# A change to a kernel

A Trainium2 kernel in Tile. Each change is traced through the code before it is run; then its result is given, and at the end why.

## The inputs

From the reference program:

~~~python
kernel_name = 'mk_hybrid_d1_jaxref_r8_c8e238'
~~~

The reference program's inputs, by name, type and shape:

~~~text
L0_attn_a_x: float32 [4, 512, 256]
L0_attn_a_W_Q: float32 [16, 256, 128]
L0_attn_a_W_K: float32 [16, 256, 128]
L0_attn_a_W_V: float32 [16, 256, 128]
L0_attn_a_W_O: float32 [16, 128, 256]
L0_attn_a_b_Q: float32 [16, 128]
L0_attn_a_b_K: float32 [16, 128]
L0_attn_a_b_V: float32 [16, 128]
L0_attn_a_b_O: float32 [256]
L0_attn_b_Wqa: float32 [256, 64]
L0_attn_b_Wqb: float32 [64, 3072]
L0_attn_b_Wkva: float32 [256, 128]
L0_attn_b_Wkvb: float32 [64, 4096]
L0_attn_b_Wout: float32 [2048, 256]
L0_ffn_conv_w: float32 [256, 2]
L0_ffn_Wq: float32 [256, 128]
L0_ffn_Wk: float32 [256, 128]
L0_ffn_Wv: float32 [256, 256]
L0_ffn_Wg: float32 [256, 256]
L0_ffn_router_w: float32 [16, 16, 2]
L0_ffn_Wout: float32 [256, 256]
~~~

## The kernel

This version passes the check below. Parts that the changes do not touch are left out, as marked.

~~~python
import math
from contextlib import ExitStack
import numpy as np
import concourse.bass as bass
import concourse.tile as tile
from concourse import mybir
from concourse._compat import with_exitstack
from concourse.masks import make_causal_mask, make_identity
F32 = mybir.dt.float32
AF = mybir.ActivationFunctionType
ALU = mybir.AluOpType
AX = mybir.AxisListType
PSUM = bass.MemoryType.PSUM
P = 128
B, S, D = 4, 512, 256
NT = S // P
DC = D // P
H = 16
DH = 128
RANK = 64
NOPE, ROPE, VDIM = 128, 64, 128
QHEAD = NOPE + ROPE
HDK, HDV = 8, 16
DK, DV = 128, 256
NIN = 2 * DK + 2 * DV + H
EPS = 1e-5
MASK = -1e30
@with_exitstack
def network(ctx: ExitStack, tc: tile.TileContext, ins: dict, out: bass.AP):
    nc = tc.nc
    const = ctx.enter_context(tc.tile_pool(name="const", bufs=1))
    xpool = ctx.enter_context(tc.tile_pool(name="x", bufs=1))
    xtpool = ctx.enter_context(tc.tile_pool(name="xT", bufs=6))
    lnpool = ctx.enter_context(tc.tile_pool(name="ln", bufs=2))
    psum = ctx.enter_context(tc.tile_pool(name="psum", bufs=1, space=PSUM))
    def ps_sc():
        return psum.tile([P, 512], F32, tag="sc", name="ps_sc", bufs=3)
    def ps_tp():
        return psum.tile([P, 512], F32, tag="tp", name="ps_tp", bufs=2)
    def ps_mm():
        return psum.tile([P, 512], F32, tag="mm", name="ps_mm", bufs=3)
    turn = [0]
    def evict(dst, src):
        turn[0] ^= 1
        if turn[0]:
            nc.vector.tensor_copy(dst, src)
        else:
            nc.scalar.copy(dst, src)
    x = [
        [xpool.tile([P, D], F32, tag=f"x{b}_{t}", name=f"x{b}_{t}") for t in range(NT)]
        for b in range(B)
    ]
    def load_x(b):
        for t in range(NT):
            nc.sync.dma_start(x[b][t], ins["x"][b, t * P : (t + 1) * P, :])
    load_x(0)
    ident = const.tile([P, P], F32, name="ident")
    make_identity(nc, ident)
    causal = const.tile([P, P], F32, name="causal")
    make_causal_mask(nc, causal, MASK)
    eps = const.tile([P, 1], F32, name="eps")
    nc.gpsimd.memset(eps, EPS)
    def layernorm_T(tiles, places):
        n = len(tiles)
        stats = lnpool.tile([P, n, 6], F32, name="stats")
        mv = lnpool.tile([P, n, 2], F32, name="mv")
        for i, xt in enumerate(tiles):
            nc.vector.bn_stats(stats[:, i, :], xt)
            nc.vector.bn_aggr(mv[:, i, :], stats[:, i, :])
        std = lnpool.tile([P, n], F32, name="std")
        nc.scalar.activation(std, mv[:, :, 1], AF.Sqrt, bias=eps, scale=1.0)
        rstd = lnpool.tile([P, n], F32, name="rstd")
        nc.vector.reciprocal(rstd, std)
        for i, (xt, place) in enumerate(zip(tiles, places)):
            xn = lnpool.tile([P, D], F32, name="xn")
            nc.vector.tensor_scalar(
                xn, xt, mv[:, i, 0:1], rstd[:, i : i + 1], ALU.subtract, ALU.mult
            )
            pt = ps_tp()
            for c in range(DC):
                nc.tensor.transpose(pt[:, c * P : (c + 1) * P], xn[:, c * P : (c + 1) * P], ident)
            evict(place, pt[:, : DC * P].rearrange("p (c s) -> p c s", c=DC))
    def new_xT():
        return xtpool.tile([P, DC, S], F32, tag="xT", name="xT")
    def xT_of_batch(b):
        xT = new_xT()
        layernorm_T(x[b], [xT[:, :, t * P : (t + 1) * P] for t in range(NT)])
        return xT
    Q = 32
    NQ = P // Q
    NB = NT * (NT + 1) // 2
    first_block = [k * NT - k * (k - 1) // 2 for k in range(NT)]
    def attend_scores(pool, mask, kT, qT, between):
        pr = pool.tile([P, NT, S], F32, tag="probs", name="probs", bufs=2)
        nmax = pool.tile([P, NT], F32, tag="nmax", name="nmax", bufs=4)
        total = pool.tile([P, NT], F32, tag="total", name="total", bufs=4)
        for t in range(NT):
            n = (t + 1) * P
            ps = ps_sc()
            nc.tensor.matmul(
                ps[:, :n], lhsT=qT[:, t * P : (t + 1) * P], rhs=kT[:, :n], start=True, stop=True
            )
            nc.vector.tensor_tensor_reduce(
                ps[:, :n], ps[:, :n], mask[:, S - n :], -1.0, 3.0e38, ALU.add, ALU.min, nmax[:, t : t + 1]
            )
            nc.scalar.activation(
                pr[:, t, :n],
                ps[:, :n],
                AF.Exp,
                bias=nmax[:, t : t + 1],
                scale=-1.0,
                accum_out=total[:, t : t + 1],
            )
            between(t)
        inv = pool.tile([P, NT], F32, tag="inv", name="inv", bufs=4)
        nc.vector.reciprocal(inv, total)
        for t in range(NT):
            n = (t + 1) * P
            nc.gpsimd.tensor_scalar(pr[:, t, :n], pr[:, t, :n], inv[:, t : t + 1], 1.0, ALU.mult, ALU.mult)
        return pr
    def turn_squares(pr, sq, k):
        f, n = first_block[k], NT - k
        nc.vector.transpose(
            sq[:, :, f : f + n, :].rearrange("p j t b -> p t j b"),
            pr[:, k:, k * P : (k + 1) * P].rearrange("p t (j b) -> p t j b", b=Q),
        )
    def carry_squares(pT, sq):
        for i in range(NQ):
            for j in range(NQ):
                nc.sync.dma_start(pT[j * Q : (j + 1) * Q, i], sq[i * Q : (i + 1) * Q, j])
    def attend_values(pT, values):
        pz = ps_mm()
        z = pz.rearrange("p (i t b) -> p i t b", i=NQ, t=NT)
        for k in range(NT):
            f, n = first_block[k], NT - k
            nc.tensor.matmul(
                z[:, :, k:, :],
                lhsT=values[k],
                rhs=pT[:, :, f : f + n, :],
                start=(k == 0),
                stop=(k == NT - 1),
            )
        return pz
    def attention_full():
        HG = 4
        with tc.tile_pool(name="aw", bufs=1) as wp, tc.tile_pool(name="a", bufs=2) as ap:
            wq = [wp.tile([P, DC, HG * DH], F32, name=f"wq{g}", tag=f"wq{g}") for g in range(H // HG)]
            wk = [wp.tile([P, DC, HG * DH], F32, name=f"wk{g}", tag=f"wk{g}") for g in range(H // HG)]
            wv = [wp.tile([P, DC, HG * DH], F32, name=f"wv{g}", tag=f"wv{g}") for g in range(H // HG)]
            bias = wp.tile([P, 3, H], F32, name="bias")
            bo = wp.tile([P, D], F32, name="bo")
            wo = wp.tile([P, H, D], F32, name="wo")
            nc.sync.dma_start(bias, ins["a_b"])
            for g in range(H // HG):
                for w, name in ((wq, "a_wq"), (wk, "a_wk"), (wv, "a_wv")):
                    nc.sync.dma_start(w[g], ins[name][:, :, g * HG * DH : (g + 1) * HG * DH])
                if g == 0:
                    nc.sync.dma_start(bo, ins["a_bo"].partition_broadcast(P))
                    for b in range(1, B):
                        load_x(b)
            nc.sync.dma_start(wo, ins["a_wo"])
            mask = wp.tile([P, S], F32, name="mask_a")
            nc.gpsimd.memset(mask[:, : S - P], 0.0)
            nc.vector.tensor_copy(mask[:, S - P :], causal)
            scale = 1.0 / math.sqrt(DH)
            bq = wp.tile([P, H], F32, name="bq")
            nc.vector.tensor_scalar(bq, bias[:, 0, :], scale, None, ALU.mult)
            xTs = {}
            def start(b):
                xTs[b] = xT_of_batch(b)
                for t in range(NT):
                    nc.gpsimd.tensor_tensor(x[b][t], x[b][t], bo, ALU.add)
            start(0)
            start(1)
            values = {}
            def project(b, h):
                xT = xTs[b]
                g, j = divmod(h, HG)
                if j == 0:
                    v = ap.tile([P, NT, HG * DH], F32, tag="v", name="v")
                    for t in range(NT):
                        pv = ps_mm()
                        for c in range(DC):
                            nc.tensor.matmul(
                                pv,
                                lhsT=xT[:, c, t * P : (t + 1) * P],
                                rhs=wv[g][:, c, :],
                                start=(c == 0),
                                stop=(c == DC - 1),
                            )
                        evict(v[:, t, :], pv)
                    values[b, g] = v
                qT = ap.tile([P, S], F32, tag="qT", name="qT", bufs=2)
                kT = ap.tile([P, S], F32, tag="kT", name="kT", bufs=2)
                for w, dst in ((wq, qT), (wk, kT)):
                    ps = ps_mm()
                    for c in range(DC):
                        nc.tensor.matmul(
                            ps,
                            lhsT=w[g][:, c, j * DH : (j + 1) * DH],
                            rhs=xT[:, c, :],
                            start=(c == 0),
                            stop=(c == DC - 1),
                        )
                    if dst is qT:
                        nc.scalar.activation(qT, ps, AF.Identity, bias=bq[:, h : h + 1], scale=scale)
                    else:
                        nc.vector.tensor_scalar(kT, ps, bias[:, 1, h : h + 1], None, ALU.add)
                return qT, kT
            heads = {}
            def finish(b, h, pT):
                g, j = divmod(h, HG)
                v = values[b, g]
                pz = attend_values(pT, [v[:, k, j * DH : (j + 1) * DH] for k in range(NT)])
                zT = ap.tile([P, NT, NQ, Q], F32, tag="zT", name="zT", bufs=10)
                nc.vector.tensor_scalar(
                    zT.rearrange("p t i b -> p i t b"),
                    pz.rearrange("p (i t b) -> p i t b", i=NQ, t=NT),
                    bias[:, 2, h : h + 1],
                    None,
                    ALU.add,
                )
                heads[h] = zT
                if h % HO == HO - 1:
                    for t in range(NT):
                        po = ps_mm()
                        for i in range(h + 1 - HO, h + 1):
                            nc.tensor.matmul(
                                po[:, :D],
                                lhsT=heads[i][:, t].rearrange("p i b -> p (i b)"),
                                rhs=wo[:, i, :],
                                start=(i % HO == 0),
                                stop=(i == h),
                            )
                        nc.vector.tensor_tensor(x[b][t], x[b][t], po[:, :D], ALU.add)
                if h == H - 1:
                    done.append(xT_of_batch(b))
            HO = 8
            done = []
            units = [(b, h) for b in range(B) for h in range(H)]
            n = len(units)
            projected = {0: project(*units[0])}
            probs, turned = {}, {}
            for i in range(n + 2):
                if i + 1 < n:
                    projected[i + 1] = project(*units[i + 1])
                sq = None
                if 0 < i <= n:
                    sq = ap.tile([P, NQ, NB, Q], F32, tag="squares", name="squares", bufs=2)
                    last = probs.pop(i - 1)
                def between(k):
                    if sq is not None:
                        turn_squares(last, sq, k)
                if i < n:
                    qT, kT = projected.pop(i)
                    probs[i] = attend_scores(ap, mask, kT, qT, between)
                else:
                    for k in range(NT):
                        between(k)
                if sq is not None:
                    turned[i - 1] = ap.tile([P, NQ, NB, Q], F32, tag="probsT", name="probsT", bufs=3)
                    carry_squares(turned[i - 1], sq)
                if i > 1:
                    finish(*units[i - 2], turned.pop(i - 2))
                if i < n and units[i][1] == H // 2 and units[i][0] + 2 < B:
                    start(units[i][0] + 2)
        return done
    fw = {}
    def gated_weights():
        w_in = const.tile([P, DC, NIN], F32, name="w_in")
        nc.sync.dma_start(w_in[:, :, : NIN - H], ins["f_in"])
        w_out = const.tile([P, DC, D], F32, name="w_out")
        nc.sync.dma_start(w_out, ins["f_out"])
        conv = const.tile([P, DC, 2], F32, name="conv")
        nc.sync.dma_start(conv, ins["f_conv"])
        rot = const.tile([P, 2, B - 1, HDK // 2], F32, name="rot")
        nc.sync.dma_start(rot, ins["c_rot"].partition_broadcast(P))
        with tc.tile_pool(name="fprep", bufs=1) as pp:
            wvT = pp.tile([P, DC, D], F32, name="wvT")
            nc.sync.dma_start(wvT, ins["f_wvT"])
            rw = pp.tile([P, DC, 2], F32, name="rw")
            nc.sync.dma_start(rw, ins["f_router"])
            diff = pp.tile([P, DC], F32, name="diff")
            nc.vector.tensor_tensor(diff, rw[:, :, 0], rw[:, :, 1], ALU.subtract)
            per_head = pp.tile([P, DC, H], F32, name="per_head")
            nc.gpsimd.memset(per_head, 1.0)
            nc.gpsimd.affine_select(
                per_head, per_head, [[P, DC], [-HDV, H]], ALU.is_ge, 0.0, base=0, channel_multiplier=1
            )
            nc.gpsimd.affine_select(
                per_head, per_head, [[-P, DC], [HDV, H]], ALU.is_ge, 0.0, base=HDV - 1, channel_multiplier=-1
            )
            for c in range(DC):
                nc.vector.tensor_scalar(
                    per_head[:, c, :], per_head[:, c, :], diff[:, c : c + 1], None, ALU.mult
                )
            for d in range(DC):
                ps = ps_mm()
                for c in range(DC):
                    nc.tensor.matmul(
                        ps[:, :H],
                        lhsT=wvT[:, c, d * P : (d + 1) * P],
                        rhs=per_head[:, c, :],
                        start=(c == 0),
                        stop=(c == DC - 1),
                    )
                nc.vector.tensor_copy(w_in[:, d, NIN - H :], ps[:, :H])
        fw.update(w_in=w_in, w_out=w_out, conv=conv, rot=rot)
    def gated(xTs, after):
        w_in, w_out, conv, rot = fw["w_in"], fw["w_out"], fw["conv"], fw["rot"]
        with tc.tile_pool(name="f", bufs=2) as fp, tc.tile_pool(name="cx", bufs=B) as cp:
            cxs = []
            for l in range(B):
                cx = cp.tile([P, DC, S], F32, tag="cx", name="cx")
                for c in range(DC):
                    nc.vector.tensor_scalar(cx[:, c, :], xTs[l][:, c, :], conv[:, c, 1:2], None, ALU.mult)
                    if l:
                        nc.vector.scalar_tensor_tensor(
                            cx[:, c, :], xTs[l - 1][:, c, :], conv[:, c, 0:1], cx[:, c, :], ALU.mult, ALU.add
                        )
                nc.scalar.activation(cx, cx, AF.Silu)
                cxs.append(cx)
            def project(t):
                qkv = fp.tile([P, B, 512], F32, tag="qkv", name="qkv")
                gate = fp.tile([P, B, DV], F32, tag="gate", name="gate")
                dl = fp.tile([P, B, H], F32, tag="dl", name="dl")
                for l in range(B):
                    pa, pb = ps_sc(), ps_mm()
                    for ps, lo, hi in ((pa, 0, 512), (pb, 512, NIN)):
                        for c in range(DC):
                            nc.tensor.matmul(
                                ps[:, : hi - lo],
                                lhsT=cxs[l][:, c, t * P : (t + 1) * P],
                                rhs=w_in[:, c, lo:hi],
                                start=(c == 0),
                                stop=(c == DC - 1),
                            )
                    nc.scalar.activation(qkv[:, l, :DK], pa[:, :DK], AF.Silu)
                    nc.scalar.copy(qkv[:, l, DK:], pa[:, DK:])
                    nc.scalar.activation(gate[:, l, :], pb[:, :DV], AF.Silu)
                    nc.vector.tensor_copy(dl[:, l, :], pb[:, DV : DV + H])
                return qkv, gate, dl
            def rotate(qkv):
                n = B - 1
# ... lines 345 to 350 left out
                tmp = [fp.tile(part, F32, tag=f"rot{i}", name=f"rot{i}", bufs=1) for i in range(4)]
                for dst, a, b in ((0, lo, cos), (1, hi, sin), (2, hi, cos), (3, lo, sin)):
                    nc.gpsimd.tensor_tensor(tmp[dst], a, b, ALU.mult)
                nc.gpsimd.tensor_tensor(lo, tmp[0], tmp[1], ALU.subtract)
                nc.gpsimd.tensor_tensor(hi, tmp[2], tmp[3], ALU.add)
            first = [0, 4, 7, 9]
            NP = 10
            def weigh(dl):
                r = fp.tile([P, B, H], F32, tag="r", name="r")
                nc.vector.tensor_scalar(r, dl, -(2.0**-25), None, ALU.is_ge)
                e = fp.tile([P, NP, H], F32, tag="e", name="e")
                for m in range(B):
                    n = B - m
                    nc.vector.tensor_tensor(
                        e[:, first[m] : first[m] + n, :],
                        r[:, m:, :],
                        r[:, m : m + 1, :].to_broadcast([P, n, H]),
                        ALU.is_equal,
                    )
                count = fp.tile([P, B, H], F32, tag="count", name="count")
                nc.vector.tensor_copy(count, e[:, 0:B, :])
                for m in range(1, B):
                    nc.vector.tensor_tensor(
                        count[:, m:, :], count[:, m:, :], e[:, first[m] : first[m] + B - m, :], ALU.add
                    )
                score = fp.tile([P, B, H], F32, tag="score", name="score")
                nc.vector.scalar_tensor_tensor(score, dl, -1.0, dl, ALU.mult, ALU.max)
                nc.scalar.activation(score, score, AF.Sigmoid)
                coef = fp.tile([P, B, H], F32, tag="coef", name="coef")
                nc.vector.reciprocal(coef, count)
                nc.vector.scalar_tensor_tensor(coef, coef, HDK**-0.5, score, ALU.mult, ALU.mult)
                for m in range(B):
                    pair = e[:, first[m] : first[m] + B - m, :]
                    nc.vector.tensor_tensor(pair, pair, coef[:, m:, :], ALU.mult)
                return e
            def mix(qkv, gate, e):
                prod = fp.tile([P, NP, DK], F32, tag="prod", name="prod", bufs=1)
                for m in range(B):
                    n = B - m
                    nc.vector.tensor_tensor(
                        prod[:, first[m] : first[m] + n, :],
                        qkv[:, m:, :DK],
                        qkv[:, m : m + 1, DK : 2 * DK].to_broadcast([P, n, DK]),
                        ALU.mult,
                    )
                a = fp.tile([P, NP, H], F32, tag="a", name="a")
                nc.vector.tensor_reduce(
                    a, prod.rearrange("p n (h d) -> p n h d", d=HDK), AX.X, ALU.add
                )
                nc.vector.tensor_tensor(a, a, e, ALU.mult)
                o = fp.tile([P, B, DV], F32, tag="o", name="o")
                for m in range(B):
                    n = B - m
                    dst = o if m == 0 else fp.tile([P, n, DV], F32, tag="part", name="part")
                    nc.vector.tensor_tensor(
                        dst.rearrange("p n (h d) -> p n h d", d=HDV),
                        qkv[:, m : m + 1, 2 * DK :]
                        .rearrange("p n (h d) -> p n h d", d=HDV)
                        .to_broadcast([P, n, H, HDV]),
                        a[:, first[m] : first[m] + n, :].unsqueeze(3).to_broadcast([P, n, H, HDV]),
                        ALU.mult,
                    )
                    if m:
                        nc.vector.tensor_tensor(o[:, m:, :], o[:, m:, :], dst, ALU.add)
                og = o.rearrange("p l (h d) -> p (l h) d", d=HDV)
                mean = fp.tile([P, B * H], F32, tag="mean", name="mean")
                nc.vector.tensor_reduce(mean, og, AX.X, ALU.add)
                nc.vector.tensor_scalar(mean, mean, 1.0 / HDV, None, ALU.mult)
                nc.vector.tensor_tensor(
                    og, og, mean.unsqueeze(2).to_broadcast([P, B * H, HDV]), ALU.subtract
                )
                sq = fp.tile([P, B * H, HDV], F32, tag="sq", name="sq", bufs=1)
                nc.scalar.activation(sq, og, AF.Square)
                var = fp.tile([P, B * H], F32, tag="var", name="var")
                nc.vector.tensor_reduce(var, sq, AX.X, ALU.add)
                nc.scalar.activation(var, var, AF.Sqrt, bias=eps, scale=1.0 / HDV)
                rstd = fp.tile([P, B * H], F32, tag="hrstd", name="hrstd")
                nc.vector.reciprocal(rstd, var)
                nc.vector.tensor_tensor(
                    og, og, rstd.unsqueeze(2).to_broadcast([P, B * H, HDV]), ALU.mult
                )
                nc.gpsimd.tensor_tensor(o, o, gate, ALU.mult)
                return o
            def finish(t, o):
                for l in range(B):
                    pt = ps_tp()
                    for c in range(DC):
                        nc.tensor.transpose(
                            pt[:, c * P : (c + 1) * P], o[:, l, c * P : (c + 1) * P], ident
                        )
                    oT = fp.tile([P, DC * P], F32, tag="oT", name="oT")
                    nc.scalar.copy(oT, pt[:, : DC * P])
                    po = ps_mm()
                    for c in range(DC):
                        nc.tensor.matmul(
                            po[:, :D],
                            lhsT=oT[:, c * P : (c + 1) * P],
                            rhs=w_out[:, c, :],
                            start=(c == 0),
                            stop=(c == DC - 1),
                        )
                    nc.vector.tensor_tensor(x[l][t], x[l][t], po[:, :D], ALU.add)
                after(t)
            projected = project(0)
            for t in range(NT):
                qkv, gate, dl = projected
                if t + 1 < NT:
                    projected = project(t + 1)
                rotate(qkv)
                o = mix(qkv, gate, weigh(dl))
                finish(t, o)
    lw = {}
    OCT = H // 8
    def lowrank_weights(wp):
        wqa = wp.tile([P, DC, 2, RANK], F32, name="wqa")
        wkv = wp.tile([P, DC, 3, 2, RANK], F32, name="wkv")
        cos = wp.tile([P, S], F32, name="cos")
        sin = wp.tile([P, S], F32, name="sin")
# ... lines 469 to 476 left out
        wq = wp.tile([P, OCT, 4, 2, RANK], F32, name="wqb")
        wqx = wp.tile([P, OCT, 4, 2, RANK], F32, name="wqx")
        pe = ins["b_wqpe"].rearrange("r i (o s p) d -> r i o s p d", s=2, p=4)
        for o in range(OCT):
            for s in range(2):
                nc.sync.dma_start(wq[RANK:, o, :, s, :], pe[:, 0, o, 1 - s])
                for i in range(2):
                    nc.sync.dma_start(wqx[i * RANK : (i + 1) * RANK, o, :, s, :], pe[:, 1, o, 1 - s])
        mask = wp.tile([P, S], F32, name="mask")
        nc.gpsimd.memset(mask[:, : S - 32], 0.0)
        for h in range(4):
            nc.vector.tensor_copy(mask[h * 32 : (h + 1) * 32, S - 32 :], causal[:32, :32])
        wvo = wp.tile([P, H // 2, D], F32, name="wvo")
        with tc.tile_pool(name="bprep", bufs=1) as pp:
            wqT = pp.tile([P, H, RANK], F32, name="wqT")
            nc.sync.dma_start(wqT, ins["b_wqT"])
            wkT = pp.tile([P, H, RANK], F32, name="wkT")
            nc.sync.dma_start(wkT, ins["b_wkT"])
            wvT = pp.tile([P, H, 2, RANK], F32, name="wvT2")
            for i in range(2):
                nc.sync.dma_start(wvT[:, :, i, :], ins["b_wvT"])
            wout = pp.tile([P, H, D], F32, name="wout")
            nc.sync.dma_start(wout, ins["b_wout"])
            for o in range(OCT):
                ps = ps_mm()
                for h in range(8):
                    nc.tensor.matmul(
                        ps[:RANK, h * RANK : (h + 1) * RANK],
                        lhsT=wqT[:, o * 8 + h, :],
                        rhs=wkT[:, o * 8 + h, :],
                        start=True,
                        stop=True,
                    )
                evict(
                    wq[:RANK, o],
                    ps[:RANK, :].rearrange("r (s p k) -> r p s k", s=2, p=4),
                )
            for h in range(H):
                ps = ps_mm()
                nc.tensor.matmul(
                    ps[:, :D],
                    lhsT=wvT[:, h].rearrange("p i r -> p (i r)"),
                    rhs=wout[:, h, :],
                    start=True,
                    stop=True,
                )
                quad, i, j = h // 4, (h % 4) // 2, h % 2
                half = slice(i * RANK, (i + 1) * RANK)
                evict(wvo[half, 2 * quad + j, :], ps[half, :D])
        lw.update(wqa=wqa, wkv=wkv, cos=cos, sin=sin, wq=wq, wqx=wqx, wvo=wvo, mask=mask)
    def attention_lowrank(xTs):
        wqa, wkv, cos, sin, wq, wqx, wvo, mask = (
            lw[k] for k in ("wqa", "wkv", "cos", "sin", "wq", "wqx", "wvo", "mask")
        )
        cos, sin = (w.rearrange("p (i q) -> p i q", q=32) for w in (cos, sin))
        scale = 1.0 / math.sqrt(QHEAD)
        lower, upper = slice(0, RANK), slice(RANK, P)
        done = []
        with tc.tile_pool(name="b", bufs=2) as bp, tc.tile_pool(name="bone", bufs=1) as op:
            probs = [op.tile([P, 4, (t + 1) * P], F32, name=f"probs{t}") for t in range(NT)]
            for t in range(NT):
                for i in range(3):
                    nc.gpsimd.memset(probs[t][:, i, t * P + (i + 1) * 32 :], 0.0)
            probsT = [
                op.tile([P, 2 * (i + 1), 2, S], F32, name=f"probsT{i}") for i in range(NT // 2)
            ]
            def rotated(first, second, ps):
                rank, straight, partner = (
                    p.rearrange("p (i q) -> p i q", q=32) for p in ps
                )
                nc.scalar.copy(first[lower], rank[lower])
                nc.scalar.copy(second[upper], rank[upper])
                t1 = bp.tile([P, S // 32, 32], F32, tag="turn1", name="turn1")
                nc.vector.tensor_tensor(t1, straight, cos, ALU.mult)
                t2 = bp.tile([P, S // 32, 32], F32, tag="turn2", name="turn2")
                nc.vector.tensor_tensor(t2, partner, sin, ALU.mult)
                nc.gpsimd.tensor_tensor(second[lower], t1[lower], t2[lower], ALU.add)
                nc.gpsimd.tensor_tensor(first[upper], t1[upper], t2[upper], ALU.add)
            batches = {}
            def compress(b):
                xT = xTs[b]
                qa = bp.tile([P, S], F32, tag="qa", name="qa")
                ps = ps_mm()
                for c in range(DC):
                    nc.tensor.matmul(
                        ps,
                        lhsT=wqa[:, c].rearrange("p i r -> p (i r)"),
                        rhs=xT[:, c, :],
                        start=(c == 0),
                        stop=(c == DC - 1),
                    )
                nc.scalar.activation(qa, ps, AF.Copy, scale=scale)
                pk = [ps_mm() for _ in range(3)]
                for i in range(3):
                    for c in range(DC):
                        nc.tensor.matmul(
                            pk[i],
                            lhsT=wkv[:, c, i].rearrange("p i r -> p (i r)"),
                            rhs=xT[:, c, :],
                            start=(c == 0),
                            stop=(c == DC - 1),
                        )
                keys = [bp.tile([P, S], F32, tag=f"kT{s}", name=f"kTb{s}") for s in range(2)]
                rotated(*(k.rearrange("p (i q) -> p i q", q=32) for k in keys), pk)
                val = bp.tile([P, NT, RANK], F32, tag="val", name="val")
                pc = ps_mm()
                for t in range(NT):
                    for c in range(DC):
                        nc.tensor.matmul(
                            pc[:, t * RANK : (t + 1) * RANK],
                            lhsT=xT[:, c, t * P : (t + 1) * P],
                            rhs=wkv[:, c, 0, 0, :],
                            start=(c == 0),
# ... lines 590 to 594 left out
            def project(b, o, p):
                if (b, o) not in queries:
                    queries[b, o] = [
                        bp.tile([P, S // 32, 4, 32], F32, tag=f"qT{s}", name=f"qTb{s}") for s in range(2)
                    ]
                qa = batches[b][0]
                pq = [ps_mm() for _ in range(3)]
                for ps, w, half in (
                    (pq[0], wq, lower),
                    (pq[1], wq, upper),
                    (pq[2], wqx, upper if p % 2 else lower),
                ):
                    nc.tensor.matmul(
                        ps,
                        lhsT=w[half, o, p].rearrange("r s k -> r (s k)"),
                        rhs=qa[half, :],
                        start=True,
                        stop=True,
                    )
                q = queries[b, o]
                rotated(q[0][:, :, p, :], q[1][:, :, p, :], pq)
            def scores(b, o, s, t):
# ... lines 617 to 619 left out
                nmax = bp.tile([P, 4], F32, tag="nmax", name="nmax", bufs=4)
                total = bp.tile([P, 4], F32, tag="total", name="total", bufs=4)
# ... lines 622 to 644 left out
                inv = bp.tile([P, 4], F32, tag="inv", name="inv", bufs=4)
# ... lines 646 to 653 left out
            def finish(b, o, s, t):
                pair, block = divmod(t, 2)
                pT = probsT[pair]
                for k in range(t + 1):
                    pt = ps_tp()
                    for i in range(4):
                        nc.tensor.transpose(
                            pt.rearrange("p (h i q) -> p h i q", h=4, i=4)[:, :, i, :],
                            probs[t][:, i, k * P : (k + 1) * P],
                            ident,
                        )
                    count[0] += 1
                    if count[0] % 3:
                        nc.scalar.copy(pT[:, k, block, :], pt)
                    else:
                        nc.vector.tensor_copy(pT[:, k, block, :], pt)
                if block == 0:
                    return
                val = batches[b][2]
                pz = ps_mm()
                for k in range(t + 1):
                    first = 0 if k < t else 1
                    for i in range(2):
                        nc.tensor.matmul(
                            pz[i * RANK : (i + 1) * RANK, first * 256 :],
                            lhsT=val[:, k, :],
                            rhs=pT[:, k, first:, i * 256 : (i + 1) * 256],
                            start=(k == 0),
                            stop=(k == t),
                        )
                quad = 2 * o + s
                if pair == 0:
                    quads[quad] = bp.tile([P, NT, 2 * P], F32, tag="zT", name="zTb", bufs=5)
                evict(quads[quad][:, t - 1 : t + 1, :].rearrange("p b n -> p (b n)"), pz)
                if quad < H // 4 - 1 or pair == 0:
                    return
                for tt in range(NT):
                    po = ps_mm()
                    for i in range(H // 2):
                        nc.tensor.matmul(
                            po[:, :D],
                            lhsT=quads[i // 2][:, tt, (i % 2) * P : (i % 2 + 1) * P],
                            rhs=wvo[:, i, :],
                            start=(i == 0),
                            stop=(i == H // 2 - 1),
                        )
                    nc.vector.tensor_tensor(x[b][tt], x[b][tt], po[:, :D], ALU.add)
                done.append(xT_of_batch(b))
            LAG = 2
# ... lines 703 to 722 left out
    with tc.tile_pool(name="bw", bufs=1) as bw:
        lowrank_weights(bw)
        lowrank_in = []
        def norm_next(t):
            if t == 0:
                lowrank_in.extend(new_xT() for _ in range(B))
            layernorm_T(
                [x[b][t] for b in range(B)],
                [lowrank_in[b][:, :, t * P : (t + 1) * P] for b in range(B)],
            )
        gated(gated_in, norm_next)
        gated_in = attention_lowrank(lowrank_in)
    def store(t):
        for b in range(B):
            nc.sync.dma_start(out[b, t * P : (t + 1) * P, :], x[b][t])
    gated(gated_in, store)
def _constants():
    f = np.float32
    j = np.arange(ROPE // 2, dtype=f)
    theta = f(10000.0) ** (f(-2.0) * j / f(ROPE))
    ang = (np.arange(S, dtype=f)[None, :] * theta[:, None].astype(f)).astype(f)
    c, s = np.cos(ang).astype(f), np.sin(ang).astype(f)
    cos = np.concatenate([np.ones((RANK, S), f), c, c])
    sin = np.concatenate([np.zeros((RANK, S), f), -s, s])
    inv = f(1.0) / f(10000.0) ** (np.arange(0, HDK, 2, dtype=f) / f(HDK))
    ang = (np.arange(1, B, dtype=f)[:, None] * inv[None, :].astype(f)).astype(f)
    rot = np.stack([np.cos(ang), np.sin(ang)]).astype(f)
    return {"c_cos": cos, "c_sin": sin, "c_rot": rot}
def _layout(inp):
    def rows(w):
        return w.reshape(-1, P, w.shape[-1]).transpose(1, 0, 2)
    def a(name):
        return np.asarray(inp[name])
    def heads(w):
        return w.transpose(1, 0, 2).reshape(D, H * DH)
    wqb = a("L0_attn_b_Wqb").reshape(RANK, H, QHEAD)
# ... lines 759 to 764 left out
    wv = a("L0_ffn_Wv")
# ... lines 766 to 788 left out
def kernel(**inputs):
# ... lines 790 to 794 left out
    for name, v in laid.items():
        arrays[f"in_{name}_dram"] = v
        ins[name] = nc.dram_tensor(
            f"in_{name}_dram", v.shape, mybir.dt.from_np(v.dtype), kind="ExternalInput"
        ).ap()
    out = nc.dram_tensor("out_0_dram", (B, S, D), F32, kind="ExternalOutput").ap()
# ... lines 801 to 805 left out
~~~

## The check

Each version is built for the chip and then run in the instruction-level simulator with its race detector on. The run must end, and the outputs must be finite and agree with the reference within bounds. A version can fail by a data race, a semaphore race, a deadlock, NaN or inf, wrong values, a read of memory that it has not written, or a refusal by the build. The simulator fills memory that was never written with NaN and refuses most reads of bytes that still belong to an earlier tile. Tile gives a tile its slot at its first write; tiles of one tag take their slots in the order in which the code first writes them, while other ready work may be reordered; a deadlock over slots is found when the kernel is built. The race detector takes semaphore waits and drains, with what follows from them, as order. Queue order serves between TensorE's matmuls and transposes, except in the row-tile case below; on another engine it does not order a compute instruction's write after an earlier compute instruction's read, whatever the distance. It also counts as data races, when nothing orders them, two engines on one PSUM bank and 32-partition quadrant, reads included; two matmuls from different row tiles of one tiling mode into one bank and quadrant; and two Pool instructions in which different Q7 cores both read or both write the same 16 partitions, the cores being counted from each operand's start partition. A wait on an engine's compute instruction covers its earlier compute instructions. Most reads of SBUF or PSUM bytes last written under another tensor's name are refused, padding included.

## Change 1, to the kernel above

~~~diff
--- before.py
+++ after.py
@@ -60,7 +60,7 @@
     make_causal_mask(nc, causal, MASK)
     eps = const.tile([P, 1], F32, name="eps")
     nc.gpsimd.memset(eps, EPS)
-    def layernorm_T(tiles, places):
+    def normalise(tiles):
         n = len(tiles)
         stats = lnpool.tile([P, n, 6], F32, name="stats")
         mv = lnpool.tile([P, n, 2], F32, name="mv")
@@ -71,53 +71,34 @@
         nc.scalar.activation(std, mv[:, :, 1], AF.Sqrt, bias=eps, scale=1.0)
         rstd = lnpool.tile([P, n], F32, name="rstd")
         nc.vector.reciprocal(rstd, std)
-        for i, (xt, place) in enumerate(zip(tiles, places)):
-            xn = lnpool.tile([P, D], F32, name="xn")
+        normed = []
+        for i, xt in enumerate(tiles):
+            xn = lnpool.tile([P, D], F32, name="xn", bufs=4)
             nc.vector.tensor_scalar(
                 xn, xt, mv[:, i, 0:1], rstd[:, i : i + 1], ALU.subtract, ALU.mult
             )
+            normed.append(xn)
+        return normed
+    def transpose_in(normed, places):
+        for xn, place in zip(normed, places):
             pt = ps_tp()
             for c in range(DC):
                 nc.tensor.transpose(pt[:, c * P : (c + 1) * P], xn[:, c * P : (c + 1) * P], ident)
             evict(place, pt[:, : DC * P].rearrange("p (c s) -> p c s", c=DC))
+    def layernorm_T(tiles, places):
+        transpose_in(normalise(tiles), places)
+    def tiles_of(xT):
+        return [xT[:, :, t * P : (t + 1) * P] for t in range(NT)]
     def new_xT():
         return xtpool.tile([P, DC, S], F32, tag="xT", name="xT")
     def xT_of_batch(b):
         xT = new_xT()
-        layernorm_T(x[b], [xT[:, :, t * P : (t + 1) * P] for t in range(NT)])
+        layernorm_T(x[b], tiles_of(xT))
         return xT
     Q = 32
     NQ = P // Q
     NB = NT * (NT + 1) // 2
     first_block = [k * NT - k * (k - 1) // 2 for k in range(NT)]
-    def attend_scores(pool, mask, kT, qT, between):
-        pr = pool.tile([P, NT, S], F32, tag="probs", name="probs", bufs=2)
-        nmax = pool.tile([P, NT], F32, tag="nmax", name="nmax", bufs=4)
-        total = pool.tile([P, NT], F32, tag="total", name="total", bufs=4)
-        for t in range(NT):
-            n = (t + 1) * P
-            ps = ps_sc()
-            nc.tensor.matmul(
-                ps[:, :n], lhsT=qT[:, t * P : (t + 1) * P], rhs=kT[:, :n], start=True, stop=True
-            )
-            nc.vector.tensor_tensor_reduce(
-                ps[:, :n], ps[:, :n], mask[:, S - n :], -1.0, 3.0e38, ALU.add, ALU.min, nmax[:, t : t + 1]
-            )
-            nc.scalar.activation(
-                pr[:, t, :n],
-                ps[:, :n],
-                AF.Exp,
-                bias=nmax[:, t : t + 1],
-                scale=-1.0,
-                accum_out=total[:, t : t + 1],
-            )
-            between(t)
-        inv = pool.tile([P, NT], F32, tag="inv", name="inv", bufs=4)
-        nc.vector.reciprocal(inv, total)
-        for t in range(NT):
-            n = (t + 1) * P
-            nc.gpsimd.tensor_scalar(pr[:, t, :n], pr[:, t, :n], inv[:, t : t + 1], 1.0, ALU.mult, ALU.mult)
-        return pr
     def turn_squares(pr, sq, k):
         f, n = first_block[k], NT - k
         nc.vector.transpose(
@@ -165,105 +146,163 @@
             scale = 1.0 / math.sqrt(DH)
             bq = wp.tile([P, H], F32, name="bq")
             nc.vector.tensor_scalar(bq, bias[:, 0, :], scale, None, ALU.mult)
-            xTs = {}
-            def start(b):
-                xTs[b] = xT_of_batch(b)
+            xTs, normed = {}, {}
+            def take_bias(b):
                 for t in range(NT):
                     nc.gpsimd.tensor_tensor(x[b][t], x[b][t], bo, ALU.add)
-            start(0)
-            start(1)
-            values = {}
-            def project(b, h):
-                xT = xTs[b]
+            for b in range(2):
+                xTs[b] = xT_of_batch(b)
+                take_bias(b)
+            values, queries, keys, probs, squares, turned, zTs = {}, {}, {}, {}, {}, {}, {}
+            def project_values(u, t):
+                b, h = units[u]
+                if t == 0:
+                    values[u] = ap.tile([P, NT, HG * DH], F32, tag="v", name="v", bufs=3)
+                pv = ps_mm()
+                for c in range(DC):
+                    nc.tensor.matmul(
+                        pv,
+                        lhsT=xTs[b][:, c, t * P : (t + 1) * P],
+                        rhs=wv[h // HG][:, c, :],
+                        start=(c == 0),
+                        stop=(c == DC - 1),
+                    )
+                nc.scalar.copy(values[u][:, t, :], pv)
+            def project(u, w):
+                b, h = units[u]
                 g, j = divmod(h, HG)
-                if j == 0:
-                    v = ap.tile([P, NT, HG * DH], F32, tag="v", name="v")
-                    for t in range(NT):
-                        pv = ps_mm()
-                        for c in range(DC):
-                            nc.tensor.matmul(
-                                pv,
-                                lhsT=xT[:, c, t * P : (t + 1) * P],
-                                rhs=wv[g][:, c, :],
-                                start=(c == 0),
-                                stop=(c == DC - 1),
-                            )
-                        evict(v[:, t, :], pv)
-                    values[b, g] = v
-                qT = ap.tile([P, S], F32, tag="qT", name="qT", bufs=2)
-                kT = ap.tile([P, S], F32, tag="kT", name="kT", bufs=2)
-                for w, dst in ((wq, qT), (wk, kT)):
-                    ps = ps_mm()
-                    for c in range(DC):
-                        nc.tensor.matmul(
-                            ps,
-                            lhsT=w[g][:, c, j * DH : (j + 1) * DH],
-                            rhs=xT[:, c, :],
-                            start=(c == 0),
-                            stop=(c == DC - 1),
-                        )
-                    if dst is qT:
-                        nc.scalar.activation(qT, ps, AF.Identity, bias=bq[:, h : h + 1], scale=scale)
-                    else:
-                        nc.vector.tensor_scalar(kT, ps, bias[:, 1, h : h + 1], None, ALU.add)
-                return qT, kT
-            heads = {}
-            def finish(b, h, pT):
-                g, j = divmod(h, HG)
-                v = values[b, g]
-                pz = attend_values(pT, [v[:, k, j * DH : (j + 1) * DH] for k in range(NT)])
-                zT = ap.tile([P, NT, NQ, Q], F32, tag="zT", name="zT", bufs=10)
+                ps = ps_mm()
+                for c in range(DC):
+                    nc.tensor.matmul(
+                        ps,
+                        lhsT=w[g][:, c, j * DH : (j + 1) * DH],
+                        rhs=xTs[b][:, c, :],
+                        start=(c == 0),
+                        stop=(c == DC - 1),
+                    )
+                if w is wq:
+                    queries[u] = ap.tile([P, S], F32, tag="qT", name="qT", bufs=2)
+                    nc.scalar.activation(
+                        queries[u], ps, AF.Identity, bias=bq[:, h : h + 1], scale=scale
+                    )
+                else:
+                    keys[u] = ap.tile([P, S], F32, tag="kT", name="kT", bufs=2)
+                    nc.vector.tensor_scalar(keys[u], ps, bias[:, 1, h : h + 1], None, ALU.add)
+            def score(u, t):
+                if t == 0:
+                    pr = ap.tile([P, NT, S], F32, tag="probs", name="probs", bufs=2)
+                    nmax = ap.tile([P, NT], F32, tag="nmax", name="nmax", bufs=4)
+                    total = ap.tile([P, NT], F32, tag="total", name="total", bufs=4)
+                    probs[u] = pr, nmax, total
+                pr, nmax, total = probs[u]
+                n = (t + 1) * P
+                ps = ps_sc()
+                nc.tensor.matmul(
+                    ps[:, :n],
+                    lhsT=queries[u][:, t * P : (t + 1) * P],
+                    rhs=keys[u][:, :n],
+                    start=True,
+                    stop=True,
+                )
+                nc.vector.tensor_tensor_reduce(
+                    ps[:, :n], ps[:, :n], mask[:, S - n :], -1.0, 3.0e38, ALU.add, ALU.min, nmax[:, t : t + 1]
+                )
+                nc.scalar.activation(
+                    pr[:, t, :n],
+                    ps[:, :n],
+                    AF.Exp,
+                    bias=nmax[:, t : t + 1],
+                    scale=-1.0,
+                    accum_out=total[:, t : t + 1],
+                )
+            def divide(u):
+                pr, _, total = probs[u]
+                inv = ap.tile([P, NT], F32, tag="inv", name="inv", bufs=4)
+                nc.vector.reciprocal(inv, total)
+                for t in range(NT):
+                    n = (t + 1) * P
+                    nc.gpsimd.tensor_scalar(
+                        pr[:, t, :n], pr[:, t, :n], inv[:, t : t + 1], 1.0, ALU.mult, ALU.mult
+                    )
+            def turn_one(u, k):
+                if k == 0:
+                    squares[u] = ap.tile([P, NQ, NB, Q], F32, tag="squares", name="squares", bufs=2)
+                turn_squares(probs[u][0], squares[u], k)
+            def carry(u):
+                turned[u] = ap.tile([P, NQ, NB, Q], F32, tag="probsT", name="probsT", bufs=2)
+                carry_squares(turned[u], squares.pop(u))
+            def mix(u):
+                b, h = units[u]
+                j = h % HG
+                v = values[u - j]
+                pz = attend_values(turned.pop(u), [v[:, k, j * DH : (j + 1) * DH] for k in range(NT)])
+                zTs[u] = ap.tile([P, NT, NQ, Q], F32, tag="zT", name="zT", bufs=9)
                 nc.vector.tensor_scalar(
-                    zT.rearrange("p t i b -> p i t b"),
+                    zTs[u].rearrange("p t i b -> p i t b"),
                     pz.rearrange("p (i t b) -> p i t b", i=NQ, t=NT),
                     bias[:, 2, h : h + 1],
                     None,
                     ALU.add,
                 )
-                heads[h] = zT
-                if h % HO == HO - 1:
-                    for t in range(NT):
-                        po = ps_mm()
-                        for i in range(h + 1 - HO, h + 1):
-                            nc.tensor.matmul(
-                                po[:, :D],
-                                lhsT=heads[i][:, t].rearrange("p i b -> p (i b)"),
-                                rhs=wo[:, i, :],
-                                start=(i % HO == 0),
-                                stop=(i == h),
-                            )
-                        nc.vector.tensor_tensor(x[b][t], x[b][t], po[:, :D], ALU.add)
-                if h == H - 1:
-                    done.append(xT_of_batch(b))
-            HO = 8
+            def output(u, t):
+                b, h = units[u]
+                po = ps_mm()
+                for i in range(HG):
+                    nc.tensor.matmul(
+                        po[:, :D],
+                        lhsT=zTs[u + i][:, t].rearrange("p i b -> p (i b)"),
+                        rhs=wo[:, h + i, :],
+                        start=(i == 0),
+                        stop=(i == HG - 1),
+                    )
+                nc.vector.tensor_tensor(x[b][t], x[b][t], po[:, :D], ALU.add)
             done = []
             units = [(b, h) for b in range(B) for h in range(H)]
             n = len(units)
-            projected = {0: project(*units[0])}
-            probs, turned = {}, {}
-            for i in range(n + 2):
-                if i + 1 < n:
-                    projected[i + 1] = project(*units[i + 1])
-                sq = None
-                if 0 < i <= n:
-                    sq = ap.tile([P, NQ, NB, Q], F32, tag="squares", name="squares", bufs=2)
-                    last = probs.pop(i - 1)
-                def between(k):
-                    if sq is not None:
-                        turn_squares(last, sq, k)
-                if i < n:
-                    qT, kT = projected.pop(i)
-                    probs[i] = attend_scores(ap, mask, kT, qT, between)
-                else:
-                    for k in range(NT):
-                        between(k)
-                if sq is not None:
-                    turned[i - 1] = ap.tile([P, NQ, NB, Q], F32, tag="probsT", name="probsT", bufs=3)
-                    carry_squares(turned[i - 1], sq)
-                if i > 1:
-                    finish(*units[i - 2], turned.pop(i - 2))
-                if i < n and units[i][1] == H // 2 and units[i][0] + 2 < B:
-                    start(units[i][0] + 2)
+            with tc.manual_schedule():
+                for t in range(NT):
+                    project_values(0, t)
+                project(0, wq)
+                project(0, wk)
+                for i in range(n + HG + 4):
+                    now = i < n
+                    if now:
+                        for t in range(3):
+                            score(i, t)
+                    if 0 < i <= n:
+                        for k in range(3):
+                            turn_one(i - 1, k)
+                    if i + 1 < n:
+                        project(i + 1, wq)
+                    if now:
+                        score(i, 3)
+                    if 0 < i <= n:
+                        turn_one(i - 1, 3)
+                        carry(i - 1)
+                    if i + 1 < n:
+                        project(i + 1, wk)
+                    if now:
+                        divide(i)
+                    if i // HG * HG + HG < n:
+                        project_values(i // HG * HG + HG, i % HG)
+                    if 1 < i < n + 2:
+                        mix(i - 2)
+                    first = (i - HG - 2) // HG * HG
+                    if 0 <= first < n:
+                        output(first, (i - HG - 2) % HG)
+                    b, h = divmod(i, H)
+                    if b + 2 < B and h in (8, 9):
+                        if h == 8:
+                            normed[b + 2] = normalise(x[b + 2])
+                            take_bias(b + 2)
+                        else:
+                            xTs[b + 2] = new_xT()
+                            transpose_in(normed[b + 2], tiles_of(xTs[b + 2]))
+                    if b and h == 6:
+                        normed[b - 1] = normalise(x[b - 1])
+                    if b and h == 7:
+                        done.append(new_xT())
+                        transpose_in(normed[b - 1], tiles_of(done[-1]))
         return done
     fw = {}
     def gated_weights():
~~~

### Trace

1. Diff in order.
- `layernorm_T` splits into `normalise` (stats, mv, std, rstd, `xn` with `bufs=4`) and `transpose_in` (tag `tp`, `evict`); `tiles_of` is new.
- `attend_scores` is removed; its body goes into `score` and `divide`.
- `start` becomes `take_bias` plus explicit calls.
- `project_values` (tag `v`, 3 slots) is spread over four trips, and `project` handles one weight per call.
- `turn_one`, `carry` (`probsT` 3 to 2), `mix` (`zT` 10 to 9) and `output` (groups of 4 heads, not 8) are new.
- The main loop sits in `tc.manual_schedule()` and runs `n + HG + 4` = 72 trips.

2. Can `xn` run out of slots? `normalise` writes four tiles before any transpose, and every caller passes four (NT = 4 or B = 4). In the loop the pairs are h == 6 then 7, and 8 then 9, so the four tiles of one call are transposed before the next call writes. With two slots this would block; `bufs=4` is exactly enough.

3. Trip i = 0. Before the loop, `values[0]`, `queries[0]` and `keys[0]` are written. The trip scores 0..2, projects wq of unit 1, scores 3, projects wk of unit 1, divides unit 0, and calls `project_values(4, 0)`. Neither turn nor mix runs. `first = (0-6)//4*4` is -8, so output is skipped. `xTs[0]` is written before the loop. Every name read has been written.

4. Trip i = 1: `turn_one(0, k)` reads `probs[0][0]`, whose rows were divided on trip 0. Block k reads rows t >= k and columns k*128 to k*128+127, all inside `pr[:, t, :n]`. No unwritten upper columns are touched.

5. Is `probs`, with two slots, reused too early? `score(i, 0)` takes the slot of unit i-2. That unit's last readers are the turns on trip i-1, earlier in the code. Likewise `queries[i+1]` takes the slot of i-1, whose last score was on trip i-1; `keys[i+1]` is the same. nmax and total have four slots and live one trip. Each slot wait points backwards in code order.

6. `squares` and `probsT`: `carry(i-1)` on trip i writes the slot that held `turned[i-3]`. `mix(i-3)` was issued on trip i-1, so it precedes. At that moment `turned[i-2]` is still live, making two in all. The 16 DMAs may wait for that PE read, which itself waits on nothing later. Two slots suffice because `if 1 < i < n + 2` puts every mix on the next trip.

7. `v` with three slots: on trips 4g..4g+3 group g+1 is filled, while mix reads group g-1 (i-2 = 4g-2 on the first trip) and later g. The slot taken on trip 4g belongs to group g-2, whose last mix, unit 4g-5, was on trip 4g-3. Group 4 is complete on trip 3 and first mixed on trip 6. `values[u - j]` has the group's first unit as key, the same key `project_values` uses. On trips 60 and later `i // HG * HG + HG` is 64, so no further fill.

8. `zT` and `output`: trip 6 has first = 0, t = 0, and reads zTs 0..3, the last of which was mixed on trip 5. Trip 9 runs `mix(7)` and then `output(0, 3)`; eight tiles are live. Trip 10 writes the ninth, zTs[8]. Trip 11 writes zTs[9] into the slot of zTs[0], which trip 9 read last. Last: trip 65 mixes unit 63; trips 66..69 output first = 60, t 0..3; trip 70 gives first = 64 and stops.

9. Are the sums right? `output` pairs `zTs[u + i]` with `wo[:, h + i, :]`, h being a multiple of 4, with start on i == 0 and stop on i == 3. Four groups per batch replace two; only the fp32 summing order differs. K, Q, V, the bias and the reduce keep their formulas.

10. Residual order: batch b-1 finishes its outputs on trip 16b+5, and `normalise(x[b-1])` runs on trip 16b+6. For b = 4 these are trips 69 and 70, with the transpose on 71, the last of 72. `take_bias(b+2)` follows the normalise of the same x and precedes any output of that batch. `done` receives batches 0..3 in order.

11. xT slots: xTs 0 and 1, then xTs[2] (trip 9), done 0 (23), xTs[3] (25), done 1 (39): six. done 2 on trip 55 takes the slot of xTs[0], long idle; done 3 takes that of xTs[1]. xTs[2] is first needed on trip 28 and xTs[3] on trip 44, well after their writing.

12. PSUM: tags `sc` 3, `tp` 2, `mm` 3 remain 8 banks. Each new use fills one tile and evacuates it. Bank overlap across engines is serialised by Tile. The Pool operands in the changed code are SBUF tiles starting at partition 0, so no core mismatch arises among them.

13. Space, bytes per partition with the 32-byte padding:
- const 512+512+32+6272+2048+32+96 = 9504
- x 16384
- xT 24576
- ln 384+4096 = 4480
- weights 49152+192+1024+16384+2048+64 = 68864
- `a`: v 24576, qT and kT 8192, probs 16384, small 384, squares 10240, probsT 10240, zT 18432 = 88448

The total is 212256. The Trainium skill's SBUF page gives about 208 KiB usable, leaving a few hundred bytes. The cut of `probsT` and `zT` pays for most of `v`. The lowrank phase gains 2048; its visible tiles reach about 202800, with the left-out lines of `scores` and `compress` not read.

14. Does a fixed order create a cycle? Every wait in steps 3 to 11, whether for data or for a slot, is on an instruction written earlier, so keeping code order on each engine leaves a consistent total order. Dependencies still carry semaphores under Tile, and the verdict does not rest on `manual_schedule` doing more than keeping code order.

15. Left out, among others: `_layout`, `compress`, `kernel`, `lowrank_weights`, `rotate`, `scores` and `weigh` in part; the change does not alter them. No fault found. The riskiest new access is the DMA write into the second `probsT` slot, closed by `mix(i - 2)` a trip earlier; the narrowest margin is the few hundred bytes of SBUF. The forecast is that the build accepts it and the values agree.

Verdict before the run: it passes the check (chance of passing: 83 in 100).

### Result

The version passed the check. It also gave the right result on a Trainium2 chip.

## Why change 1 passed

A near version deadlocked:

~~~text
DeadlockException: Deadlock detected!
Tile v_564 (needed by I-568, InstTensorCopy from kernel.py::170) is waiting for a slot of tag 'v' (without tag= or offset=, a tile's tag is its name) of pool 'a' (bufs=2); all of that tag's slots are held by v_243, v_305.
Tile ps_sc_600 (needed by I-601, InstMatmult from kernel.py::200) is waiting for a slot of tag 'sc' of pool 'psum' (bufs=3); all of that tag's slots are held by ps_sc_579, ps_sc_583, ps_sc_587.
If the tiles on a line above must be live at the same time, raise bufs= for their tag or give some of them another tag.
  line 840, in kernel: with tile.TileContext(nc) as tc:
~~~

From that version to this one:

~~~diff
--- before.py
+++ after.py
@@ -158,5 +158,5 @@
                 b, h = units[u]
                 if t == 0:
-                    values[u] = ap.tile([P, NT, HG * DH], F32, tag="v", name="v")
+                    values[u] = ap.tile([P, NT, HG * DH], F32, tag="v", name="v", bufs=3)
                 pv = ps_mm()
                 for c in range(DC):
@@ -230,5 +230,5 @@
                 turn_squares(probs[u][0], squares[u], k)
             def carry(u):
-                turned[u] = ap.tile([P, NQ, NB, Q], F32, tag="probsT", name="probsT", bufs=3)
+                turned[u] = ap.tile([P, NQ, NB, Q], F32, tag="probsT", name="probsT", bufs=2)
                 carry_squares(turned[u], squares.pop(u))
             def mix(u):
~~~

The narrowest place is tag `v`. On trip 4, `project_values(8, 0)` writes a third value tile through `nc.scalar.copy(values[u][:, t, :], pv)`. Units 2 and 3 still need `values[0]`: `mix(i - 2)` reaches unit 3 only on trip 5. Groups 0 and 1 are live, so the third needs its own slot, which `bufs=3` gives. The next reuse is trip 8, where group 3 takes group 0's slot, released after trip 5.

The near version had the pool's default of two. Its message says v_564, needed by an InstTensorCopy, waits while v_243 and v_305 hold both slots. Likely those are groups 0 and 1. With code order kept inside `tc.manual_schedule()`, the later `AF.Exp` activations queue behind that copy on ScalarE. The three `sc` tiles of trip 5 are then not released, so ps_sc_600, likely `score(5, 3)`, blocks TensorE. `mix(3)`, which would free group 0, stands behind it: a cycle.

The deciding rule, a tile waits while all of its tag's slots are held, comes from the message. The reader's later position comes from the code.

The trace in hindsight. Step 7 decided it: the slot taken on trip 4g belongs to group g-2, last mixed on trip 4g-3, which recounts correctly. It did not spell out that two slots would make the copy wait for a later mix, but it closed the real risk. Three slips in the trace do not touch the verdict. In step 7, "Group 4" is the group keyed 4, which is group 1 in that step's numbering, and the fill index is 64 only on trips 60 to 63 and 68 or more from trip 64, still with no fill. In step 15, `weigh` is listed as left out in part, but it is printed whole. Step 13 recounts to 212256 with a few hundred bytes left, and the pass settles that the build found room. Step 14 rested on a guess that `manual_schedule` keeps code order. The deadlock message fits that.

To carry over. When a hand-ordered loop fills the next group's tile while older groups are still being read, count the groups live at the first write. If the last reader that frees a slot stands later in the code than the write that needs it, follow the in-order engines for a cycle.
